# A change to a kernel

A Trainium2 kernel in raw Bass. Each change is traced through the code before it is run; then its result is given, and at the end why.

## The inputs

From the reference program:

~~~python
kernel_name = 'mk_early_fusion_d4_tok_img1024_r4_73052e'
~~~

The reference program's inputs, by name, type and shape:

~~~text
x: float32 [32, 3, 96, 96]
txt: float32 [32, 77, 256]
L0_tok_W: float32 [256, 768]
L0_tok_b: float32 [256]
L0_tok_cls_token: float32 [1, 1, 256]
L0_tok_pos_embedding: float32 [1, 37, 256]
L0_attn_Wq: float32 [256, 256]
L0_attn_Wk: float32 [256, 256]
L0_attn_Wv: float32 [256, 256]
L0_attn_Wp: float32 [256, 256]
L0_attn_bp: float32 [256]
L0_attn_Wr: float32 [16, 16, 128]
L0_attn_br: float32 [16, 128]
L0_ffn_gate_w: float32 [8, 256]
L0_ffn_gate_b: float32 [8]
L0_ffn_expert_bias: float32 [8]
L0_ffn_w1: float32 [8, 256, 1024]
L0_ffn_b1: float32 [8, 1024]
L0_ffn_w2: float32 [8, 1024, 256]
L0_ffn_b2: float32 [8, 256]
L1_attn_w_q: float32 [256, 256]
L1_attn_s_q: float32 []
L1_attn_b_q: float32 [256]
L1_attn_w_k: float32 [256, 256]
L1_attn_s_k: float32 []
L1_attn_b_k: float32 [256]
L1_attn_w_v: float32 [256, 256]
L1_attn_s_v: float32 []
L1_attn_b_v: float32 [256]
L1_attn_w_o: float32 [256, 256]
L1_attn_s_o: float32 []
L1_attn_b_o: float32 [256]
L1_ffn_attn_norm_w: float32 [256]
L1_ffn_ffn_norm_w: float32 [256]
L1_ffn_wq: float32 [256, 256]
L1_ffn_wk: float32 [64, 256]
L1_ffn_wv: float32 [64, 256]
L1_ffn_wo: float32 [256, 256]
L1_ffn_gate_w: float32 [8, 256]
L1_ffn_expert_w: float32 [8, 256, 256]
L2_attn_Wq: float32 [256, 256]
L2_attn_Wf: float32 [256, 256]
L2_attn_Wi: float32 [256, 256]
L2_attn_Wo: float32 [256, 256]
L2_ffn_w_gate: float32 [1024, 256]
L2_ffn_w_up: float32 [1024, 256]
L2_ffn_w_down: float32 [256, 1024]
L3_attn_Wq: float32 [256, 256]
L3_attn_Wk: float32 [256, 256]
L3_attn_Wv: float32 [256, 256]
L3_attn_Wo: float32 [256, 256]
L3_attn_lambda_q1: float32 [8]
L3_attn_lambda_k1: float32 [8]
L3_attn_lambda_q2: float32 [8]
L3_attn_lambda_k2: float32 [8]
L3_attn_subln_w: float32 [16]
L3_ffn_gate_w: float32 [8, 256]
L3_ffn_w1: float32 [8, 256, 256]
L3_ffn_w2: float32 [8, 256, 256]
~~~

## The kernel

This version passes the check below. Parts that the changes do not touch are left out, as marked.

~~~python
import math
from contextlib import ExitStack
import numpy as np
import concourse.bass as bass
# ... lines 5 to 10 stand in the diff
P = 128
NI = 96
PATCH = 16
NPATCH = (NI // PATCH) ** 2
CLS = 1 + NPATCH
NTXT = 77
T = CLS + NTXT
B = 32
D = 256
KD = D // P
G = 4
NG = B // G
N = G * T
H = 16
DH = D // H
E = 8
FF = 1024
KT = 3 * PATCH * PATCH // P
BANK = 512
ROUND = 1.5 * 2.0 ** 23
def flat(ap):
    return ap.rearrange("p a b -> p (a b)")
class Link:
    def __init__(self, eng, sem, i=0, per=0):
        self.eng, self.sem, self.base, self.per, self.n = eng, sem, i * per, per, 0
    def after(self, ins):
        ins.then_inc(self.sem, 1)
        self.n += 1
        self.eng.wait_ge(self.sem, self.base + self.n)
    def end(self):
        assert self.per in (0, self.n), (self.per, self.n)
class Core:
    def __init__(self, nc, stack):
        self.nc, self.in_use = nc, []
        self.resid = self.sb(stack, "resid", [P, B, D])
        self.moments = self.sb(stack, "moments", [P, B, 2])
        self.rstd = self.sb(stack, "rstd", [P, B])
        self.ident = self.sb(stack, "ident", [P, P])
        self.ones = self.sb(stack, "ones", [P, P])
    def sb(self, stack, name, shape, dt=F32):
        return stack.enter_context(self.nc.sbuf_tensor(name, shape, dt))
    def banks(self, stack, name, n, dt=F32):
        return stack.enter_context(self.nc.psum_tensor(name, [P, n, BANK], dt))
    def sems(self, names, phase):
        made = [self.nc.alloc_semaphore(f"{phase}_{n}") for n in names.split()]
        self.in_use += made
        return made
# ... lines 58 to 69 left out
def stats(eng, link, six, tiles):
    eng.memset(six[0:1, 0, 8:9], 0.0)
    for n, (src, _) in enumerate(tiles):
        last = eng.bn_stats(six[:T, n, 0:6], src)
# ... lines 74 to 76 left out
        last = eng.bn_aggr(six[:T, n, 6:8], six[:T, n, 0:6])
    link.after(last)
    eng.memset(six[0:1, 0, 8:9], 0.0)
    for n, (_, dst) in enumerate(tiles):
        last = eng.tensor_copy(dst, six[:T, n, 6:8])
    return last
def constants(c):
    (zero, made) = c.sems("zero made", "const")
    with c.nc.Block() as block:
        @block.vector
        def _(dve):
            dve.memset(c.ones[:], 1.0)
        @block.gpsimd
        def _(pool):
            pool.memset(c.ident[:], 0.0).then_inc(zero, 1)
            pool.wait_ge(zero, 1)
            pool.affine_select(out=c.ident[:], in_=c.ident[:], compare_op=ALU.not_equal, fill=1.0,
                               base=0, pattern=[[-1, P]], channel_multiplier=1).then_inc(made, 1)
            pool.wait_ge(made, 1)
def inverse_deviation(c, eps, ph):
    added, rooted, inverted = c.sems("added rooted inverted", ph + "_rstd")
    with c.nc.Block() as block:
        @block.vector
        def _(dve):
            dve.tensor_scalar(c.rstd[:T, :], c.moments[:T, :, 1], eps, None, ALU.add).then_inc(added, 1)
            dve.wait_ge(rooted, 1)
            dve.reciprocal(c.rstd[:T, :], c.rstd[:T, :]).then_inc(inverted, 1)
            dve.wait_ge(inverted, 1)
        @block.scalar
        def _(act):
            act.wait_ge(added, 1)
            act.activation(c.rstd[:T, :], c.rstd[:T, :], ACT.Sqrt).then_inc(rooted, 1)
def tokens(c, a):
    nc = c.nc
    with ExitStack() as st:
        patches = c.sb(st, "patches", [P, 2, KT, G, CLS])
        weight = c.sb(st, "tok_w", [P, KT, D])
        base = c.sb(st, "tok_base", [P, D])
        first = c.sb(st, "tok_first", [P, D])
        six = c.sb(st, "tok_six", [P, G, 9])
        acc = c.banks(st, "tok_acc", 4)
        (text_in, fixed_in, cls_in, patch_in0, patch_in1, summed, based, acc_free, link_s) = c.sems(
# ... lines 119 to 122 left out
            def _(sp):
                sp.dma_start(weight[:], a["tok_w"]).then_inc(fixed_in, 16)
                sp.dma_start(base[:CLS, :], a["tok_pos"]).then_inc(fixed_in, 16)
                sp.dma_start(first[:CLS, :], row(a["tok_b"], CLS)).then_inc(fixed_in, 16)
                sp.wait_ge(fixed_in, 48)
                sp.dma_start(first[0:1, :], a["tok_cls"]).then_inc(cls_in, 16)
                with sp.Fori(0, NG // 2) as i:
                    for u in range(2):
                        sp.wait_ge(summed, 2 * i + u + 1)
                        sp.dma_start(patches[:, u], a["patches"][bass.ds(2 * i + u, 1)].rearrange(
                            "a p k g c -> p (a k) g c")).then_inc(patch_in[u], 16)
            @block.scalar
            def _(act):
                act.dma_start(c.resid[CLS:T, :, :], a["txt"]).then_inc(text_in, 16)
# ... lines 137 to 176 left out
        def _(sp):
            sp.dma_start(out.rearrange("b t d -> t b d"), c.resid[:T, :, :]).then_inc(stored, 16)
            sp.wait_ge(stored, 16)
def normalize(dve, c, z, g, scale=None):
    for j in range(G):
        b = G * g + j
        last = dve.tensor_scalar(z[:T, j, :], c.tile(b), c.mean(b),
                                 c.scale(b) if scale is None else scale[:T, bass.ds(b, 1)],
                                 ALU.subtract, ALU.mult)
    return last
# ... lines 187 to 197 left out
def token_product(pe, out, xt, weight, bias=None, ones=None):
# ... lines 199 to 206 left out
def add_to_residual(dve, c, y, g):
    for j in range(G):
        b = G * g + j
        last = dve.tensor_tensor(c.tile(b), y[:T, j // 2, j % 2 * D:(j % 2 + 1) * D], c.tile(b), ALU.add)
    return last
def tile_stats(dve, c, link, six, g):
    return stats(dve, link, six, [(c.tile(G * g + j), flat(c.moments[:T, bass.ds(G * g + j, 1), :]))
# ... lines 214 to 219 left out
def random_feature_attention(c, a):
    nc = c.nc
    inverse_deviation(c, 1e-5, "rff")
    with ExitStack() as st:
# ... lines 224 to 231 left out
        zt = c.sb(st, "rff_zt", [P, KD, N])
# ... lines 233 to 245 left out
        six = c.sb(st, "rff_six", [P, G, 9])
# ... lines 247 to 255 left out
        with nc.Block() as block:
            @block.sync
            def _(sp):
                for w, name in ((wq, "rff_wq"), (wk, "rff_wk"), (wv, "rff_wv"), (wp, "rff_wp"),
                                (br, "rff_br"), (bp, "rff_bp")):
                    sp.dma_start(w[:], a[name]).then_inc(w_in, 16)
                sp.wait_ge(cleared, 1)
                for s in range(P // DH):
                    sp.dma_start(wr[DH * s:DH * (s + 1), s:H:P // DH, :], a["rff_wr"][:, s:H:P // DH, :])\
                      .then_inc(wr_in, 16)
            @block.tensor
            def _(pe):
# ... lines 268 to 271 left out
                with pe.Fori(0, NG) as g:
# ... lines 273 to 321 left out
                    token_product(pe, pp[:, 0:2], ot, wp, bp, c.ones).then_inc(y_sum, 1)
            @block.scalar
            def _(act):
                act.sem_inc(waves_ready, 2)
                act.wait_ge(fixed, 1)
                with act.Fori(0, NG) as g:
                    act.wait_ge(zt_sum, g + 1)
                    act.activation(zt[:], pg[:, :, :N], ACT.Copy).then_inc(zt_ready, 1)
# ... lines 330 to 345 left out
            def _(dve):
                dve.memset(wr[:], 0.0).then_inc(cleared, 1)
# ... lines 348 to 350 left out
                dve.wait_ge(w_in, 96)
# ... lines 352 to 359 left out
                dve.sem_inc(done, 1)
                dve.sem_inc(pair_ready, 2)
                with dve.Fori(0, NG) as g:
                    link = Link(dve, link_s, g, H + 5)
                    normalize(dve, c, z, g).then_inc(z_ready, 1)
# ... lines 365 to 377 left out
                    for h in range(H):
# ... lines 379 to 381 left out
                        link.after(dve.tensor_scalar(rounded[:, h % 2], angle, br[:, h:h + 1], ROUND,
                                                     ALU.add, ALU.add))
                        last = dve.scalar_tensor_tensor(less[:, h % 2], rounded[:, h % 2], ROUND, angle,
                                                        ALU.subtract, ALU.subtract)
                        last.then_inc(less_ready, 1)
                        if h % 4 == 2 and h >= 6:
                            keep_mix(h // 4 - 1)
                        if h >= 1:
                            keep_pair(h - 1)
                    keep_pair(H - 1)
                    keep_mix(H // 4 - 1)
                    dve.wait_ge(mix_ready, 4 * g + 4)
                    link.after(dve.tensor_scalar(inverse[:T], mixed[:T, :, :, DH], 1e-6 * RFF, None, ALU.add))
                    link.after(dve.reciprocal(inverse[:T], inverse[:T]))
                    dve.tensor_tensor(o[:T].rearrange("p j (h d) -> p h j d", h=H), mixed[:T, :, :, 0:DH],
                                      inverse[:T].unsqueeze(3).to_broadcast([T, H, G, DH]), ALU.mult)\
                       .then_inc(o_ready, 1)
                    dve.wait_ge(y_sum, g + 1)
                    link.after(add_to_residual(dve, c, pp[:, 0:2], g))
# ... lines 401 to 409 stand in the diff
    with ExitStack() as st:
        wg = c.sb(st, r.ph + "_wg", [P, KD, E])
        extra = c.sb(st, r.ph + "_extra", [P, 2, E])
        norm = c.sb(st, r.ph + "_norm", [P, KD])
        z = c.sb(st, r.ph + "_z", [P, 2, G, D])
        zt = c.sb(st, r.ph + "_zt", [P, 2, KD, N])
        pt = c.banks(st, r.ph + "_pt", 4)
        pl = c.banks(st, r.ph + "_pl", 2)
        (w_in, z_ready, zt_sum, zt_ready, copied, logits_sum, logits_ready, link_s) = c.sems(
            "w_in z_ready zt_sum zt_ready copied logits_sum logits_ready link", r.ph + "_gather")
        names = [w_gate] + list(gate_biases) + ([w_norm] if w_norm else [])
        with nc.Block() as block:
            @block.sync
            def _(sp):
                sp.dma_start(wg[:], a[w_gate]).then_inc(w_in, 16)
                for n, name in enumerate(gate_biases):
                    sp.dma_start(extra[:T, n, :], row(a[name], T)).then_inc(w_in, 16)
                if w_norm:
                    sp.dma_start(norm[:], a[w_norm]).then_inc(w_in, 16)
            @block.tensor
            def _(pe):
                pe.sem_inc(zt_sum, 2)
                pe.sem_inc(logits_sum, 2)
                pe.wait_ge(w_in, 16 * len(names))
                with pe.Fori(0, NG // 2) as i:
                    for u in range(2):
                        n = 2 * i + u
                        pe.wait_ge(z_ready, n + 1)
                        pe.wait_ge(zt_ready, n + 1)
                        to_features(pe, c, pt[:, 2 * u:2 * u + 2], z[:, u]).then_inc(zt_sum, 1)
                        pe.wait_ge(zt_ready, n + 3)
                        pe.wait_ge(logits_ready, n + 1)
                        for j in range(G):
                            for k in range(KD):
                                last = pe.matmul(pl[:T, u, j * E:(j + 1) * E], zt[:, u, k, j * T:(j + 1) * T],
                                                 wg[:, k, :], start=k == 0, stop=k == KD - 1)
                        last.then_inc(logits_sum, 1)
            @block.scalar
            def _(act):
                act.sem_inc(zt_ready, 2)
                act.wait_ge(w_in, 16 * len(names))
                with act.Fori(0, NG // 2) as i:
                    for u in range(2):
# ... lines 453 to 459 stand in the diff
                        last.then_inc(zt_ready, 1)
            @block.gpsimd
            def _(pool):
                pool.sem_inc(copied, 2)
# ... lines 464 to 471 stand in the diff
                dve.wait_ge(w_in, 16 * len(names))
                link = Link(dve, link_s)
                def logits(n, u):
                    dve.wait_ge(logits_sum, n + 3)
                    dst = r.share[:T, bass.ds(G * n, G), :]
                    src = pl[:T, u, :G * E].rearrange("p (j e) -> p j e", j=G)
                    bias = [extra[:T, m:m + 1, :].to_broadcast([T, G, E]) for m in range(len(gate_biases))]
                    if bias:
                        dve.tensor_tensor(dst, src, bias[0], ALU.add).then_inc(logits_ready, 1)
                        dve.wait_ge(logits_ready, n + 3)
                        for m in bias[1:]:
                            dve.tensor_tensor(dst, dst, m, ALU.add)
                    else:
                        dve.tensor_scalar(dst, src, 0.0, None, ALU.add).then_inc(logits_ready, 1)
# ... lines 486 to 491 stand in the diff
def ranks(dve, link, r, above, tie, before, rank):
    mine = r.share[:T].unsqueeze(3).to_broadcast([T, B, E, E])
    other = r.share[:T].unsqueeze(2).to_broadcast([T, B, E, E])
    dve.tensor_tensor(above[:T], other, mine, ALU.is_gt)
    link.after(dve.tensor_tensor(tie[:T], other, mine, ALU.is_equal))
    link.after(dve.tensor_tensor(tie[:T], tie[:T],
                                 before[:T].unsqueeze(1).to_broadcast([T, B, E, E]), ALU.mult))
    link.after(dve.tensor_tensor(above[:T], above[:T], tie[:T], ALU.add))
    link.after(dve.tensor_reduce(rank[:T], above[:T], AX.X, ALU.add))
def lower_index(pool, made, before):
    pool.memset(before[:], 1.0).then_inc(made, 1)
# ... lines 503 to 561 stand in the diff
    flat_share = r.share[:T].rearrange("p b e -> p (b e)")
    with ExitStack() as st:
        w1 = c.sb(st, r.ph + "_w1", [P, 2, KD, nf * P])
        w2 = c.sb(st, r.ph + "_w2", [P, 2, nf, D])
        b1 = c.sb(st, r.ph + "_b1", [P, 2, nf])
        loads = 3 if bias else 2
        inner = c.sb(st, r.ph + "_inner", [P, 2, nf, N])
        ph = c.banks(st, r.ph + "_ph", 4)
        py = c.banks(st, r.ph + "_py", 4)
        (w_in0, w_in1, inner_sum, inner_ready, y_sum, added) = c.sems(
            "w_in0 w_in1 inner_sum inner_ready y_sum added", r.ph + "_experts")
        w_in = (w_in0, w_in1)
        with nc.Block() as block:
            @block.sync
            def _(sp):
                with sp.Fori(0, E // 2) as i:
                    for v in range(2):
                        sp.wait_ge(y_sum, NG * (2 * i + v + 1))
                        sp.dma_start(w1[:, v], a[w1n][bass.ds(2 * i + v, 1)].rearrange(
                            "a p k f -> p (a k) f")).then_inc(w_in[v], 16)
                        if bias:
                            sp.dma_start(b1[:, v], a[bias][bass.ds(2 * i + v, 1)].rearrange(
                                "a p f -> p (a f)")).then_inc(w_in[v], 16)
                        sp.dma_start(w2[:, v], a[w2n][bass.ds(2 * i + v, 1)].rearrange(
                            "a p k f -> p (a k) f")).then_inc(w_in[v], 16)
            @block.tensor
            def _(pe):
                pe.sem_inc(y_sum, 2 * NG)
                with pe.Fori(0, E // 2) as i:
                    for v in range(2):
                        with pe.Fori(0, NG // 2) as q:
                            for u in range(2):
                                n = NG * (2 * i + v) + 2 * q + u
                                if u == 0:
                                    pe.wait_ge(w_in[v], 16 * loads * (i + 1))
                                for f in range(nf):
                                    bank = (nf * u + f) % 4
                                    pe.wait_ge(inner_ready, nf * n + f + 1)
                                    for k in range(KD):
                                        last = pe.matmul(ph[:, bank, :N], w1[:, v, k, f * P:(f + 1) * P],
                                                         r.zt[:, k, bass.ds(N * (2 * q + u), N)],
                                                         start=k == 0, stop=k == KD - 1)
                                    last.then_inc(inner_sum, 1)
                                pe.wait_ge(added, n + 1)
                                for j in range(G):
                                    for f in range(nf):
                                        if j == 0:
                                            pe.wait_ge(inner_ready, nf * n + f + 5)
# ... lines 610 to 612 left out
                                last.then_inc(y_sum, 1)
            @block.scalar
            def _(act):
                act.sem_inc(inner_ready, 4)
                with act.Fori(0, E // 2) as i:
                    for v in range(2):
                        with act.Fori(0, NG // 2) as q:
                            for u in range(2):
                                n = NG * (2 * i + v) + 2 * q + u
                                if bias and u == 0:
                                    act.wait_ge(w_in[v], 16 * loads * (i + 1))
                                act.wait_ge(y_sum, 2 * NG + n - 1)
                                for f in range(nf):
                                    act.wait_ge(inner_sum, nf * n + f + 1)
                                    act.activation(inner[:, u, f, :], ph[:, (nf * u + f) % 4, :N], func,
                                                   bias=b1[:, v, f:f + 1] if bias else 0.0).then_inc(inner_ready, 1)
            @block.vector
            def _(dve):
                dve.sem_inc(added, 2)
                with dve.Fori(0, E // 2) as i:
                    for v in range(2):
                        with dve.Fori(0, NG // 2) as q:
                            for u in range(2):
                                n = NG * (2 * i + v) + 2 * q + u
                                dve.wait_ge(y_sum, 2 * NG + n + 1)
                                dve.wait_ge(added, n + 2)
                                for j in range(G):
                                    b = G * (2 * q + u) + j
                                    last = dve.scalar_tensor_tensor(
                                        c.tile(b), py[:T, 2 * u + j // 2, j % 2 * D:(j % 2 + 1) * D],
                                        flat_share[:, bass.ds(E * b + 2 * i + v, 1)], c.tile(b),
                                        ALU.mult, ALU.add)
                                last.then_inc(added, 1)
def all_stats(c, ph):
    with ExitStack() as st:
        six = c.sb(st, ph + "_six", [P, G, 9])
        link_s, done = c.sems("link done", ph + "_stats")
        with c.nc.Block() as block:
            @block.vector
            def _(dve):
                dve.sem_inc(done, 1)
                with dve.Fori(0, NG) as g:
                    link = Link(dve, link_s, g, 2)
                    dve.wait_ge(done, g + 1)
                    tile_stats(dve, c, link, six, g).then_inc(done, 1)
                    link.end()
# ... lines 659 to 670 stand in the diff
        self.ph, self.dm, self.kv, self.scale, self.causal = ph, dm, kv, scale, causal
        self.affine, self.norm, self.differential, self.keep = affine, norm, differential, keep
NX = 16
LAMBDA_INIT = 0.8 - 0.6 * math.exp(-0.3 * 12)
LARGEST = float(np.finfo(np.float32).max)
def softmax_attention(c, a, s):
    nc = c.nc
    ph, dm = s.ph, s.dm
    maps = D // dm
    nr = G * maps // NX
    nh = P // dm
    share = maps // H
    with ExitStack() as st:
# ... lines 684 to 697 left out
        scale2 = c.sb(st, ph + "_scale2", [P, B])
        z = c.sb(st, ph + "_z", [P, G, D])
        zt = c.sb(st, ph + "_zt", [P, KD, N])
# ... lines 701 to 706 left out
        pt = c.sb(st, ph + "_pt", [P, 2, NX, T])
# ... lines 708 to 713 left out
        six = c.sb(st, ph + "_six", [P, G, 9])
# ... lines 715 to 717 left out
        (w_in, own_made, fixed, prep_s, lam_sum, lam_exp, z_ready, zt_sum, zt_ready, qk_sum, qk_ready, v_sum,
         v_ready, masked, score_sum, less_ready, exp_ready, turned, kept, mix_sum, mix_ready, square_ready,
         root_ready, o_ready, ot_sum, ot_ready, y_sum, done, link_s) = c.sems(
# ... lines 721 to 738 left out
        with nc.Block() as block:
            @block.sync
            def _(sp):
                for dst, src in loads:
                    sp.dma_start(dst, src).then_inc(w_in, 16)
            @block.gpsimd
            def _(pool):
                pool.memset(own[:], 1.0).then_inc(own_made, 1)
                pool.memset(future[:], 0.0).then_inc(own_made, 1)
                pool.tensor_copy(identh[:], c.ident[:]).then_inc(own_made, 1)
                pool.wait_ge(own_made, 3)
                pool.affine_select(out=own[:], in_=own[:], compare_op=ALU.is_ge, fill=0.0, base=0,
                                   pattern=[[-dm, nh]], channel_multiplier=1).then_inc(own_made, 1)
                pool.affine_select(out=future[:], in_=future[:], compare_op=ALU.is_ge, fill=-1e30, base=0,
                                   pattern=[[0, 4], [-1, T]], channel_multiplier=1).then_inc(own_made, 1)
                pool.wait_ge(own_made, 5)
                pool.affine_select(out=own[:], in_=own[:], compare_op=ALU.is_ge, fill=0.0, base=dm - 1,
                                   pattern=[[dm, nh]], channel_multiplier=-1).then_inc(own_made, 1)
# ... lines 757 to 769 left out
            def _(pe):
                pe.sem_inc(score_sum, 2)
                pe.sem_inc(mix_sum, 2)
                pe.wait_ge(w_in, 16 * len(loads))
                pe.wait_ge(own_made, 6)
                with pe.Fori(0, NG) as g:
                    pe.wait_ge(z_ready, g + 1)
# ... lines 777 to 801 left out
                    def turn(n, q):
# ... lines 803 to 840 left out
            def _(act):
# ... lines 842 to 848 left out
                with act.Fori(0, NG) as g:
# ... lines 850 to 855 left out
                    for n, dst in enumerate((qt, kt)):
                        for m in range(KD):
                            if s.affine:
                                last = act.activation(dst[:, m, :], ps[:, 2 * n + m, :N], ACT.Identity,
                                                      bias=fore[:, n, m:m + 1], scale=factors[:, n:n + 1])
# ... lines 861 to 1005 left out
def weigh_two(c, r):
    with ExitStack() as st:
        above, tie = (c.sb(st, f"two_{n}", [P, B, E, E]) for n in ("above", "tie"))
        rank, taken = (c.sb(st, f"two_{n}", [P, B, E]) for n in ("rank", "taken"))
        before = c.sb(st, "two_before", [P, E, E])
        most, total = (c.sb(st, f"two_{n}", [P, B]) for n in ("most", "total"))
        made, link_s, less_ready, exp_ready = c.sems("made link less_ready exp_ready", "two")
        with c.nc.Block() as block:
            @block.gpsimd
            def _(pool):
                lower_index(pool, made, before)
            @block.scalar
            def _(act):
                act.wait_ge(less_ready, 1)
                act.activation(r.share[:T], r.share[:T], ACT.Exp).then_inc(exp_ready, 1)
# ... lines 1021 to 1035 left out
def linear_experts(c, r, a, name):
# ... lines 1037 to 1039 left out
    with ExitStack() as st:
        w = c.sb(st, r.ph + "_w", [P, KD, E * D])
        py = c.banks(st, r.ph + "_py", 8)
        w_in, y_sum, added = c.sems("w_in y_sum added", r.ph + "_experts")
        with nc.Block() as block:
            @block.sync
            def _(sp):
                sp.dma_start(w[:], a[name]).then_inc(w_in, 16)
            @block.tensor
            def _(pe):
                pe.wait_ge(w_in, 16)
                with pe.Fori(0, E) as e:
                    for n in range(pairs):
                        pe.wait_ge(added, pairs * e + n + 1)
                        for j in range(2):
                            b = 2 * n + j
                            for k in range(KD):
                                last = pe.matmul(py[:T, n % 8, j * D:(j + 1) * D], r.zt[:, k, b * T:(b + 1) * T],
                                                 w[:, k, bass.ds(D * e, D)], start=k == 0, stop=k == KD - 1)
                        last.then_inc(y_sum, 1)
# ... lines 1060 to 1072 left out
def grouped_block(c, a):
    inverse_deviation(c, 1e-5, "gqa")
    with ExitStack() as st:
        inner = c.sb(st, "gqa_inner", [P, B, D])
# ... lines 1077 to 1080 left out
            def _(dve):
                dve.tensor_tensor(c.rstd[:T, :], c.moments[:T, :, 0], c.moments[:T, :, 0], ALU.mult).then_inc(squared, 1)
                dve.wait_ge(squared, 1)
                dve.tensor_tensor(c.moments[:T, :, 1], c.moments[:T, :, 1], c.rstd[:T, :], ALU.add)\
                   .then_inc(squared, 1)
                dve.wait_ge(squared, 2)
# ... lines 1087 to 1102 left out
def route_by_threshold(c, r):
    nc = c.nc
    with ExitStack() as st:
        above, tie = (c.sb(st, f"cap_{n}", [P, B, E, E]) for n in ("above", "tie"))
        rank, value, at_least, equal = (c.sb(st, f"cap_{n}", [P, B, E]) for n in ("rank", "value", "at_least", "equal"))
        places, runs, totals = (c.sb(st, f"cap_{n}", [P, E, B]) for n in ("places", "runs", "totals"))
        before = c.sb(st, "cap_before", [P, E, E])
        earlier = c.sb(st, "cap_earlier", [P, P])
        most = c.sb(st, "cap_most", [P, B])
        count, level, step, trial, room = (c.sb(st, f"cap_{n}", [P, E]) for n in ("count", "level", "step", "trial", "room"))
        pc = c.banks(st, "cap_pc", 3)
        made, link_s, less_ready, exp_ready, counted, summed, counted2, summed2, marked, prefixed, scan_s = c.sems(
            "made link less_ready exp_ready counted summed counted2 summed2 marked prefixed scan", "cap")
# ... lines 1116 to 1120 left out
            def _(pool):
                lower_index(pool, made, before)
                pool.memset(earlier[:], 1.0).then_inc(made, 1)
                pool.wait_ge(made, 3)
                pool.affine_select(out=earlier[:], in_=earlier[:], compare_op=ALU.is_gt, fill=0.0, base=0,
                                   pattern=[[1, P]], channel_multiplier=-1).then_inc(made, 1)
            @block.scalar
            def _(act):
                act.wait_ge(less_ready, 1)
                act.activation(r.share[:T], r.share[:T], ACT.Exp).then_inc(exp_ready, 1)
            @block.tensor
            def _(pe):
                with pe.Fori(0, steps) as i:
                    pe.wait_ge(counted, i + 1)
                    pe.matmul(pc[:, 0, :E], c.ones[:T, :], count[:T, :], start=True, stop=True).then_inc(summed, 1)
                pe.wait_ge(counted2, 1)
                pe.matmul(pc[:, 0, :E], c.ones[:T, :], count[:T, :], start=True, stop=True).then_inc(summed2, 1)
                pe.wait_ge(made, 4)
                pe.wait_ge(marked, 1)
                marks = equal[:T].rearrange("p b e -> p (b e)")
                pe.matmul(pc[:T, 1, :B * E], earlier[:T, :T], marks, start=True, stop=True)
                pe.matmul(pc[:T, 2, :B * E], c.ones[:T, :T], marks, start=True, stop=True).then_inc(prefixed, 1)
# ... lines 1143 to 1218 left out
        zt = c.sb(st, "gla_zt", [P, KD, N])
        rows = c.sb(st, "gla_rows", [P, G, 2, D])
        high, total = (c.sb(st, f"gla_{n}", [P, G * 2]) for n in ("high", "total"))
        v = c.sb(st, "gla_v", [P, G, D])
        fall = c.sb(st, "gla_fall", [P, G, D])
        after = c.sb(st, "gla_after", [P, G, D])
# ... lines 1225 to 1232 left out
        six = c.sb(st, "gla_six", [P, G, 9])
# ... lines 1234 to 1245 left out
            def _(sp):
                for dst, name in ((wqf[:, :, :D], "gla_wq"), (wqf[:, :, D:], "gla_wf"), (wv[:], "gla_wv"),
                                  (wo[:], "gla_wo")):
                    sp.dma_start(dst, a[name]).then_inc(w_in, 16)
# ... lines 1250 to 1429 left out
        xt = c.sb(st, "bit_xt", [P, KD, N], BF16)
        size, grid, back, back2 = (c.sb(st, f"bit_{n}", [P, G]) for n in ("size", "grid", "back", "back2"))
        swish = c.sb(st, "bit_swish", [P, 2, FF])
        inner = c.sb(st, "bit_inner", [P, 2, FF])
# ... lines 1434 to 1436 left out
        six = c.sb(st, "bit_six", [P, G, 9])
# ... lines 1438 to 1440 left out
        py = c.banks(st, "bit_py", 2)
# ... lines 1442 to 1447 left out
            def _(sp):
                for n, name in enumerate(("bit_gate", "bit_up", "bit_down")):
                    sp.dma_start(w[:, n, :], a[name].rearrange("p k f -> p (k f)")).then_inc(w_in, 16)
# ... lines 1451 to 1474 left out
                    def turn(j):
                        pe.wait_ge(i_ready, G * g + j + 1)
                        pe.wait_ge(it_ready, G * g + j + 1)
                        for f in range(NF):
                            last = pe.transpose(pi[:, 0, f * P:f * P + T], ih[:T, j % 2, f * P:(f + 1) * P],
                                                identh[:T, :T])
                        last.then_inc(it_sum, 1)
# ... lines 1482 to 1645 left out
~~~

## The check

Each version is built for the chip and then run in the instruction-level simulator with its race detector on. The run must end, and the outputs must be finite and agree with the reference within bounds. A version can fail by a data race, a semaphore race, a deadlock, NaN or inf, wrong values, a read of memory that it has not written, or a refusal by the build. The simulator fills memory that was never written with NaN and refuses most reads of bytes that still belong to an earlier tile. The race detector takes semaphore waits and drains, with what follows from them, as order. Queue order serves between TensorE's matmuls and transposes, except in the row-tile case below; on another engine it does not order a compute instruction's write after an earlier compute instruction's read, whatever the distance. It also counts as data races, when nothing orders them, two engines on one PSUM bank and 32-partition quadrant, reads included; two matmuls from different row tiles of one tiling mode into one bank and quadrant; and two Pool instructions in which different Q7 cores both read or both write the same 16 partitions, the cores being counted from each operand's start partition. A wait on an engine's compute instruction covers its earlier compute instructions. Most reads of SBUF or PSUM bytes last written under another tensor's name are refused, padding included.

## Change 1, to the kernel above

~~~diff
--- before.py
+++ after.py
@@ -5,6 +5,7 @@
 from concourse import mybir
 F32 = mybir.dt.float32
 BF16 = mybir.dt.bfloat16
+I32 = mybir.dt.int32
 ALU = mybir.AluOpType
 ACT = mybir.ActivationFunctionType
 AX = mybir.AxisListType
@@ -401,9 +402,12 @@
                     tile_stats(dve, c, link, six, g).then_inc(done, 1)
                     link.end()
 class Routing:
-    def __init__(self, c, st, ph):
-        self.ph = ph
-        self.zt = c.sb(st, ph + "_zta", [P, KD, B * T])
+    def __init__(self, c, st, ph, rows=False):
+        self.ph, self.rows = ph, rows
+        if rows:
+            self.z = c.sb(st, ph + "_zr", [P, B, D])
+        else:
+            self.zt = c.sb(st, ph + "_zta", [P, KD, B * T])
         self.share = c.sb(st, ph + "_share", [P, B, E])
 def gather_tokens(c, r, z_of, w_gate, gate_biases, w_norm, a):
     nc = c.nc
@@ -453,7 +457,8 @@
                         n = 2 * i + u
                         act.wait_ge(zt_sum, n + 3)
                         act.wait_ge(logits_sum, n + 1)
-                        act.wait_ge(copied, n + 1)
+                        if not r.rows:
+                            act.wait_ge(copied, n + 1)
                         for k in range(KD):
                             last = act.activation(zt[:, u, k, :], pt[:, 2 * u + k, :N], ACT.Copy,
                                                   scale=norm[:, k:k + 1] if w_norm else 1.0)
@@ -464,8 +469,12 @@
                 with pool.Fori(0, NG // 2) as i:
                     for u in range(2):
                         n = 2 * i + u
-                        pool.wait_ge(zt_ready, n + 3)
-                        pool.tensor_copy(r.zt[:, :, bass.ds(N * n, N)], zt[:, u]).then_inc(copied, 1)
+                        if r.rows:
+                            pool.wait_ge(z_ready, n + 1)
+                            pool.tensor_copy(r.z[:T, bass.ds(G * n, G), :], z[:T, u]).then_inc(copied, 1)
+                        else:
+                            pool.wait_ge(zt_ready, n + 3)
+                            pool.tensor_copy(r.zt[:, :, bass.ds(N * n, N)], zt[:, u]).then_inc(copied, 1)
             @block.vector
             def _(dve):
                 dve.sem_inc(logits_ready, 2)
@@ -486,6 +495,8 @@
                 with dve.Fori(0, NG // 2) as i:
                     for u in range(2):
                         dve.wait_ge(zt_sum, 2 * i + u + 1)
+                        if r.rows:
+                            dve.wait_ge(copied, 2 * i + u + 1)
                         z_of(dve, z[:, u], 2 * i + u).then_inc(z_ready, 1)
                     for u in range(2):
                         logits(2 * i + u, u)
@@ -503,59 +514,233 @@
     pool.wait_ge(made, 1)
     pool.affine_select(out=before[:], in_=before[:], compare_op=ALU.is_gt, fill=0.0, base=0,
                        pattern=[[1, E], [-1, E]], channel_multiplier=0).then_inc(made, 1)
-def route_first(c, r, a):
-    nc = c.nc
+S = 256
+NS = S // P
+NB = (B * T + E * (S - 1)) // S
+SMALLEST = 0.5 - 0.5 / S
+class Dispatch:
+    def __init__(self, c, st, ph):
+        self.slot = c.sb(st, ph + "_slot", [P, B], I32)
+        self.expert = c.sb(st, ph + "_expert", [1, NB], I32)
+        self.x = c.nc.dram_tensor(ph + "_xd", (NB * S, D), F32, kind="Internal").ap()
+        self.y = c.nc.dram_tensor(ph + "_yd", (NB * S, D), F32, kind="Internal").ap()
+def route_first(c, r, d):
     with ExitStack() as st:
         above, tie = (c.sb(st, f"first_{n}", [P, B, E, E]) for n in ("above", "tie"))
-        rank = c.sb(st, "first_rank", [P, B, E])
+        rank, chosen, place = (c.sb(st, f"first_{n}", [P, B, E]) for n in ("rank", "chosen", "place"))
+        runs, totals, places = (c.sb(st, f"first_{n}", [P, E, B]) for n in ("runs", "totals", "places"))
         before = c.sb(st, "first_before", [P, E, E])
-        b2 = c.sb(st, "first_b2", [G * E, G, D])
-        chosen = c.sb(st, "first_chosen", [G * E, 2, T])
+        earlier = c.sb(st, "first_earlier", [P, P])
+        blocks, start, end, total = (c.sb(st, f"first_{n}", [P, E]) for n in ("blocks", "start", "end", "total"))
+        number = c.sb(st, "first_number", [1, NB], I32)
+        block_of = c.sb(st, "first_block_of", [1, NB])
+        passed = c.sb(st, "first_passed", [1, NB, E])
+        slot = c.sb(st, "first_slot", [P, B])
+        zero = c.sb(st, "first_zero", [P, D])
         pc = c.banks(st, "first_pc", 2)
-        py = c.banks(st, "first_py", 4)
-        (b2_in, cleared, made, link_s, shared, turned, kept, y_sum, added) = c.sems(
-            "b2_in cleared made link shared turned kept y_sum added", "first")
-        with nc.Block() as block:
+        (made, link_s, shared, prefixed, zero_made, cleared, slotted, sent) = c.sems(
+            "made link shared prefixed zero_made cleared slotted sent", "first")
+        with c.nc.Block() as block:
             @block.sync
             def _(sp):
-                sp.wait_ge(cleared, 1)
-                for j in range(G):
-                    sp.dma_start(b2[j * E:(j + 1) * E, j, :], a["top1_b2"]).then_inc(b2_in, 16)
+                sp.wait_ge(zero_made, 1)
+                sp.dma_start(d.x.rearrange("(p a) f -> p a f", p=P),
+                             zero[:].unsqueeze(1).to_broadcast([P, NB * NS, D])).then_inc(cleared, 16)
             @block.gpsimd
             def _(pool):
-                pool.memset(b2[:], 0.0).then_inc(cleared, 1)
+                pool.memset(zero[:], 0.0).then_inc(zero_made, 1)
                 lower_index(pool, made, before)
+                pool.memset(earlier[:], 1.0).then_inc(made, 1)
+                pool.wait_ge(made, 3)
+                pool.affine_select(out=earlier[:], in_=earlier[:], compare_op=ALU.is_gt, fill=0.0, base=0,
+                                   pattern=[[1, P]], channel_multiplier=-1).then_inc(made, 1)
+                pool.iota(number[:], [[1, NB]], base=0, channel_multiplier=0).then_inc(made, 1)
+                pool.wait_ge(cleared, 16)
+                pool.wait_ge(slotted, 1)
+                for b in range(B):
+                    pool.indirect_dma_start(d.x, bass.IndirectOffsetOnAxis(ap=d.slot[:T, b:b + 1], axis=0),
+                                            r.z[:T, b, :], None).then_inc(sent, 16)
+                pool.wait_ge(sent, 16 * B)
+            @block.tensor
+            def _(pe):
+                pe.wait_ge(made, 4)
+                pe.wait_ge(shared, 1)
+                marks = chosen[:T].rearrange("p b e -> p (b e)")
+                pe.matmul(pc[:T, 0, :B * E], earlier[:T, :T], marks, start=True, stop=True)
+                pe.matmul(pc[:T, 1, :B * E], c.ones[:T, :T], marks, start=True, stop=True).then_inc(prefixed, 1)
             @block.vector
             def _(dve):
                 link = Link(dve, link_s)
-                dve.wait_ge(made, 2)
+                dve.wait_ge(made, 5)
+                dve.memset(runs[:], 1.0)
+                link.after(dve.tensor_copy(block_of[:], number[:]))
                 ranks(dve, link, r, above, tie, before, rank)
-                dve.tensor_scalar(r.share[:T], rank[:T], 0.0, None, ALU.is_equal).then_inc(shared, 1)
-                for g in range(NG):
-                    dve.wait_ge(turned, g + 1)
-                    if g >= 2:
-                        dve.wait_ge(y_sum, g - 1)
-                    dve.tensor_copy(chosen[:, g % 2, :], pc[:G * E, g % 2, :T]).then_inc(kept, 1)
-                    dve.wait_ge(y_sum, g + 1)
-                    add_to_residual(dve, c, py[:, 2 * (g % 2):2 * (g % 2) + 2], g).then_inc(added, 1)
+                dve.memset(runs[:, :, 0:1], 0.0)
+                dve.tensor_scalar(chosen[:T], rank[:T], 0.0, None, ALU.is_equal).then_inc(shared, 1)
+                dve.wait_ge(prefixed, 1)
+                link.after(dve.tensor_copy(totals[:T], pc[:T, 1, :B * E].rearrange("p (b e) -> p e b", e=E)))
+                link.after(dve.tensor_tensor_scan(places[:T].rearrange("p e b -> p (e b)"),
+                                                  runs[:T].rearrange("p e b -> p (e b)"),
+                                                  totals[:T].rearrange("p e b -> p (e b)"), 0.0, ALU.mult, ALU.add))
+                link.after(dve.tensor_copy(total[:T, :], places[:T, :, B - 1]))
+                link.after(dve.tensor_tensor(places[:T], places[:T], totals[:T], ALU.subtract))
+                link.after(dve.tensor_scalar(blocks[:T, :], total[:T, :], 1.0 / S, SMALLEST, ALU.mult, ALU.add))
+                link.after(dve.tensor_scalar(blocks[:T, :], blocks[:T, :], ROUND, None, ALU.add))
+                link.after(dve.tensor_scalar(blocks[:T, :], blocks[:T, :], ROUND, None, ALU.subtract))
+                link.after(dve.tensor_tensor(above[:T, 0], before[:T],
+                                             blocks[:T, :].unsqueeze(1).to_broadcast([T, E, E]), ALU.mult))
+                link.after(dve.tensor_reduce(start[:T, :], above[:T, 0], AX.X, ALU.add))
+                dve.tensor_tensor(end[:T, :], start[:T, :], blocks[:T, :], ALU.add)
+                link.after(dve.tensor_tensor(place[:T], places[:T].rearrange("p e b -> p b e"),
+                                             pc[:T, 0, :B * E].rearrange("p (b e) -> p b e", e=E), ALU.add))
+                link.after(dve.tensor_scalar(start[:T, :], start[:T, :], float(S), None, ALU.mult))
+                link.after(dve.tensor_tensor(place[:T], place[:T],
+                                             start[:T, :].unsqueeze(1).to_broadcast([T, B, E]), ALU.add))
+                link.after(dve.tensor_tensor(place[:T], place[:T], chosen[:T], ALU.mult))
+                link.after(dve.tensor_reduce(slot[:T, :], place[:T], AX.X, ALU.add))
+                dve.tensor_copy(d.slot[:T, :], slot[:T, :]).then_inc(slotted, 1)
+                link.after(dve.tensor_tensor(passed[:], block_of[:].unsqueeze(2).to_broadcast([1, NB, E]),
+                                             end[0:1, :].unsqueeze(1).to_broadcast([1, NB, E]), ALU.is_ge))
+                link.after(dve.tensor_reduce(block_of[:], passed[:], AX.X, ALU.add))
+                link.after(dve.tensor_scalar(block_of[:], block_of[:], float(E - 1), None, ALU.min))
+                dve.tensor_copy(d.expert[:], block_of[:])
+def expert_blocks(c, d, a):
+    nf = FF // P
+    with ExitStack() as st:
+        x = c.sb(st, "blocks_x", [P, 2, NS, D])
+        xt = c.sb(st, "blocks_xt", [P, 2, KD, S])
+        w1 = c.sb(st, "blocks_w1", [P, 2, KD, FF])
+        w2 = c.sb(st, "blocks_w2", [P, 2, nf, D])
+        b1 = c.sb(st, "blocks_b1", [P, 2, nf])
+        b2 = c.sb(st, "blocks_b2", [P, 2, D])
+        inner = c.sb(st, "blocks_inner", [P, 2, nf, S])
+        y = c.sb(st, "blocks_y", [P, 2, NS, D])
+        pt = c.banks(st, "blocks_pt", 2)
+        ph = c.banks(st, "blocks_ph", 4)
+        py = c.banks(st, "blocks_py", 2)
+        (x_in0, x_in1, w_in0, w_in1, turned, xt_ready, inner_sum, inner_ready, y_sum, y_ready, y_out0,
+         y_out1) = c.sems("x_in0 x_in1 w_in0 w_in1 turned xt_ready inner_sum inner_ready y_sum y_ready "
+                          "y_out0 y_out1", "top1_blocks")
+        x_in, w_in, y_out = (x_in0, x_in1), (w_in0, w_in1), (y_out0, y_out1)
+        x_blocks, y_blocks = (t.rearrange("(k s p) f -> k p s f", s=NS, p=P) for t in (d.x, d.y))
+        with c.nc.Block() as block:
+            @block.sync
+            def _(sp):
+                with sp.Fori(0, NB // 2) as i:
+                    for u in range(2):
+                        k = 2 * i + u
+                        sp.wait_ge(turned, k + 1)
+                        sp.dma_start(x[:, u], x_blocks[bass.ds(k, 1)].rearrange(
+                            "a p s f -> p (a s) f")).then_inc(x_in[u], 16)
+                        e = sp.value_load(d.expert[0:1, bass.ds(k, 1)], min_val=0, max_val=E - 1)
+                        sp.wait_ge(y_ready, k + 1)
+                        sp.dma_start(w1[:, u], a["top1_w1"][bass.ds(e, 1)].rearrange(
+                            "a p k f -> p (a k) f")).then_inc(w_in[u], 16)
+                        sp.dma_start(b1[:, u], a["top1_b1"][bass.ds(e, 1)].rearrange(
+                            "a p f -> p (a f)")).then_inc(w_in[u], 16)
+                        sp.dma_start(w2[:, u], a["top1_w2"][bass.ds(e, 1)].rearrange(
+                            "a p k f -> p (a k) f")).then_inc(w_in[u], 16)
+                        sp.dma_start(b2[:, u], a["top1_b2"][bass.ds(e, 1)].to_broadcast([P, D])).then_inc(
+                            w_in[u], 16)
             @block.tensor
             def _(pe):
-                pe.wait_ge(shared, 1)
-                pe.wait_ge(b2_in, 16 * G)
+                pe.sem_inc(turned, 2)
+                def turn(k, u, i):
+                    pe.wait_ge(x_in[u], 16 * (i + 1))
+                    pe.wait_ge(xt_ready, k + 1)
+                    for m in range(KD):
+                        for s in range(NS):
+                            last = pe.transpose(pt[:, u, m * S + s * P:m * S + (s + 1) * P],
+                                                x[:, u, s, m * P:(m + 1) * P], c.ident[:])
+                    last.then_inc(turned, 1)
+                with pe.Fori(0, NB // 2) as i:
+                    for u in range(2):
+                        k = 2 * i + u
+                        turn(k, u, i)
+                        pe.wait_ge(xt_ready, k + 3)
+                        pe.wait_ge(w_in[u], 64 * (i + 1))
+                        for f in range(nf):
+                            if f % 2 == 0:
+                                pe.wait_ge(inner_ready, nf // 2 * k + f // 2 + 1)
+                            for m in range(KD):
+                                last = pe.matmul(ph[:, f // 2, f % 2 * S:(f % 2 + 1) * S],
+                                                 w1[:, u, m, f * P:(f + 1) * P], xt[:, u, m, :],
+                                                 start=m == 0, stop=m == KD - 1)
+                            if f % 2 == 1:
+                                last.then_inc(inner_sum, 1)
+                        pe.wait_ge(y_ready, k + 1)
+                        for s in range(NS):
+                            for f in range(nf):
+                                if s == 0 and f % 2 == 0:
+                                    pe.wait_ge(inner_ready, nf // 2 * k + f // 2 + 5)
+                                last = pe.matmul(py[:, u, s * D:(s + 1) * D],
+                                                 inner[:, u, f, s * P:(s + 1) * P], w2[:, u, f, :],
+                                                 start=f == 0, stop=f == nf - 1)
+                        last.then_inc(y_sum, 1)
+            @block.scalar
+            def _(act):
+                act.sem_inc(inner_ready, 4)
+                with act.Fori(0, NB // 2) as i:
+                    for u in range(2):
+                        k = 2 * i + u
+                        act.wait_ge(w_in[u], 64 * (i + 1))
+                        act.wait_ge(y_ready, k + 1)
+                        for f in range(0, nf, 2):
+                            act.wait_ge(inner_sum, nf // 2 * k + f // 2 + 1)
+                            act.activation(inner[:, u, f, :], ph[:, f // 2, :S], ACT.Relu, bias=b1[:, u, f:f + 1])
+                            act.activation(inner[:, u, f + 1, :], ph[:, f // 2, S:], ACT.Relu,
+                                           bias=b1[:, u, f + 1:f + 2]).then_inc(inner_ready, 1)
+            @block.vector
+            def _(dve):
+                dve.sem_inc(xt_ready, 2)
+                dve.sem_inc(y_ready, 2)
+                with dve.Fori(0, NB // 2) as i:
+                    for u in range(2):
+                        k = 2 * i + u
+                        dve.wait_ge(turned, k + 3)
+                        dve.tensor_scalar(xt[:, u].rearrange("p m t -> p (m t)"), pt[:, u, :], 0.0, None,
+                                          ALU.add).then_inc(xt_ready, 1)
+                        dve.wait_ge(y_sum, k + 1)
+                        dve.wait_ge(y_out[u], 16 * i)
+                        for s in range(NS):
+                            last = dve.tensor_tensor(y[:, u, s, :], py[:, u, s * D:(s + 1) * D], b2[:, u], ALU.add)
+                        last.then_inc(y_ready, 1)
+            @block.gpsimd
+            def _(pool):
+                with pool.Fori(0, NB // 2) as i:
+                    for u in range(2):
+                        k = 2 * i + u
+                        pool.wait_ge(y_ready, k + 3)
+                        pool.dma_start(y_blocks[bass.ds(k, 1)].rearrange("a p s f -> p (a s) f"),
+                                       y[:, u]).then_inc(y_out[u], 16)
+                for u in range(2):
+                    pool.wait_ge(y_out[u], 16 * (NB // 2))
+def collect_rows(c, d, ph):
+    with ExitStack() as st:
+        y = c.sb(st, ph + "_row", [P, 2, G, D])
+        six = c.sb(st, ph + "_rsix", [P, G, 9])
+        fetched0, fetched1, link_s, done = c.sems("fetched0 fetched1 link done", ph + "_collect")
+        fetched = (fetched0, fetched1)
+        with c.nc.Block() as block:
+            @block.gpsimd
+            def _(pool):
                 for g in range(NG):
                     if g >= 2:
-                        pe.wait_ge(kept, g - 1)
-                    pe.transpose(pc[:G * E, g % 2, :T],
-                                 r.share[:T, G * g:G * (g + 1), :].rearrange("p j e -> p (j e)"),
-                                 c.ident[:T, :T]).then_inc(turned, 1)
-                    pe.wait_ge(kept, g + 1)
-                    if g >= 2:
-                        pe.wait_ge(added, g - 1)
-                    for m in range(2):
-                        last = pe.matmul(py[:T, 2 * (g % 2) + m, :], chosen[:, g % 2, :],
-                                         b2[:, 2 * m:2 * m + 2, :].rearrange("p j d -> p (j d)"),
-                                         start=True, stop=True)
-                    last.then_inc(y_sum, 1)
+                        pool.wait_ge(done, g - 1)
+                    for j in range(G):
+                        pool.indirect_dma_start(y[:T, g % 2, j, :], None, d.y, bass.IndirectOffsetOnAxis(
+                            ap=d.slot[:T, G * g + j:G * g + j + 1], axis=0)).then_inc(fetched[g % 2], 16)
+            @block.vector
+            def _(dve):
+                link = Link(dve, link_s)
+                for g in range(NG):
+                    if g >= 1:
+                        dve.wait_ge(done, g)
+                    dve.wait_ge(fetched[g % 2], 16 * G * (g // 2 + 1))
+                    tiles = c.resid[:T, G * g:G * (g + 1), :]
+                    link.after(dve.tensor_tensor(tiles, y[:T, g % 2], tiles, ALU.add))
+                    stats(dve, link, six, [(c.resid[:T, G * g + j, :], c.moments[:T, G * g + j, :])
+                                           for j in range(G)]).then_inc(done, 1)
 def experts(c, r, a, names, nf, func, bias):
     nc = c.nc
     w1n, w2n = names
@@ -659,12 +844,14 @@
 def top1_experts(c, a):
     inverse_deviation(c, 1e-5, "top1")
     with ExitStack() as st:
-        r = Routing(c, st, "top1")
-        gather_tokens(c, r, lambda dve, z, g: normalize(dve, c, z, g), "top1_wg",
-                      ("top1_gate_b", "top1_expert_bias"), None, a)
-        route_first(c, r, a)
-        experts(c, r, a, ("top1_w1", "top1_w2"), FF // P, ACT.Relu, "top1_b1")
-    all_stats(c, "top1")
+        d = Dispatch(c, st, "top1")
+        with ExitStack() as st2:
+            r = Routing(c, st2, "top1", rows=True)
+            gather_tokens(c, r, lambda dve, z, g: normalize(dve, c, z, g), "top1_wg",
+                          ("top1_gate_b", "top1_expert_bias"), None, a)
+            route_first(c, r, d)
+        expert_blocks(c, d, a)
+        collect_rows(c, d, "top1")
 class Attention:
     def __init__(self, ph, dm=DH, kv=H, scale=DH ** -0.5, causal=False, affine=False, norm=None,
                  differential=False, keep=None):
~~~

### Trace

Step 1. The hunks in order.
- Header: adds `I32`.
- `Routing`: `rows=True` allocates `z [P,B,D]` in place of `zt`.
- `gather_tokens`, scalar: the `copied` wait is skipped for rows.
- `gather_tokens`, gpsimd: copies `z[:T, u]` to `r.z` after `z_ready`.
- `gather_tokens`, vector: waits `copied` before rewriting `z`.
- New `S`, `NS`, `NB`, `SMALLEST` and `Dispatch` (SBUF `slot`, `expert`; DRAM `x`, `y`).
- `route_first`: computes slots and block experts, clears `d.x`, scatters rows.
- `expert_blocks`: new pipeline, 2+4+2 PSUM banks, twelve semaphores.
- `collect_rows`: gathers rows, adds them to the residual, takes stats.
- `top1_experts`: rewired, `all_stats` dropped for this layer.

Step 2. Constants. T = 114, B = 32, so 3648 tokens. `NB` = (3648 + 2040)//256 = 22, an even number, and no split over 8 experts needs more than 22 blocks. DRAM tensors have 5632 rows. Rounding: n = 0 gives 0.498, so 0; n = 1 gives 0.50195, so 1; n = 256 gives 1.498, so 1; n = 257 gives 1.50195, so 2. The two `ROUND` instructions are separate writes, which give an integer.

Step 3. Gather. Can the vector engine overwrite `z[:, u]` under the Pool copy? `copied` starts at 2. At n = 2 it must reach 3, which is the copy of n = 0; at n = 7 it must reach 8, the copy of n = 5. The copy itself waits `z_ready` n+1. PE's old read stays guarded by `zt_sum`. Does scalar still need `copied`? Pool no longer reads `zt`, and PE's reads of n-2 are covered by `logits_sum` n+1, which starts at 2. Other callers keep `rows=False` and `r.zt`. Since `w_norm` is None, `z` carries the same values as `zt`.

Step 4. `made` in `route_first`. `lower_index` gives 1 and 2, the `earlier` memset 3, its select 4, iota 5. Pool waits 3 before the select. PE waits 4 and vector waits 5, so all constants are complete. `earlier[k,i]` is 1 where i > k, so the product is an exclusive prefix over partitions.

Step 5. Vector chain. `runs` is set to 1, then linked; its first column is zeroed later, and the later wait on `prefixed` follows `chosen`, which comes after it. The scan restarts at each expert, since runs is 0 at b = 0. `total` is taken from the inclusive places and linked before `places` is reduced by `totals`. `above[:T, 0]` was last read by the linked rank reduction. `start[i]` sums blocks j < i, because `before[i,j]` is i > j. `end` is not linked, yet the following linked `place` instruction covers it before `start` is scaled in place. Each add has at most one PSUM input. `place` times `chosen` leaves one term per token, an integer below 5632, exact in fp32.

Step 6. Expert table. Block k counts experts whose `end` is at most k, clamped to 7. Unused blocks read expert 7 on zero rows, harmless. `d.expert` is written last with no increment. Is it complete when the next block's `value_load` reads it? The block exit is not printed. `constants` likewise leaves the `c.ones` memset without an increment, and PE reads it in later blocks; that is evidence of a drain at block end, though the line itself is unseen.

Step 7. Scatter. The clear writes 128 × 44 rows, all 5632, and Pool waits `cleared` 16 and `slotted` 1. Then 32 scatters are in flight, with distinct rows, since slot = expert start + earlier tiles + earlier partitions. The Trainium skill's DMA page requires unique indices within one DMA; each has 114 distinct ones. Nothing orders the scatters among themselves, so the only question is whether the detector takes the real rows or the whole `d.x`. By real rows nothing overlaps. The final wait of 512 covers every increment. `r.z` rows come from an earlier block.

Step 8. `expert_blocks` loads. SP at k waits `turned` k+1 (starts 2): k = 2 needs turn 0, which frees `x[:, 0]`. Weights wait `y_ready` k+1: k = 2 needs block 0 fully finished, hence PE, scalar and the bias read too. Per-slot `w_in[u]` gets four times 16, waited as 64(i+1); last trip 704. No later increment can enter before both waiting engines have passed. `x_in[u]` is likewise separated by `turned`.

Step 9. PE. `turn` at k waits `xt_ready` k+1, so `pt` bank u is drained of k-2. Four transposes fill columns 0 to 511. Vector's `xt` write at k waits `turned` k+3; PE issued it after the k-2 matmuls, and a wait covers earlier instructions. For `ph`, k = 0 waits 1 to 4 against a start of 4; k = 1, f = 0 waits 5, the scalar release of bank 0. Bank f//2 holds two halves; the first half's group closes before the second starts, so clearing its bits loses nothing. Second stage waits 4k + f/2 + 5, exactly activation pair f/2. `py` bank u waits for `y_ready` of k-2; each half sums 8 terms before the next.

Step 10. Scalar, vector, output. Scalar rewrites `inner[:, u]` only after `y_ready` of k-2. Vector waits `y_sum` k+1 and `y_out[u]` 16i; Pool stores k at `y_ready` k+3, which is after block k. At k = 21 it needs 24 = 2+22. Does a cycle arise? Block k+2's weights depend on block k only, and nothing in k depends on k+2. Pool drains both `y_out` at 176, so all 5632 rows of `d.y` exist.

Step 11. Space. PSUM is 8 banks. SBUF here adds about 64 KiB to about 34 KiB of core tensors; routing holds far less than the limit. GpSimd touches no PSUM.

Step 12. `collect_rows`. Pool at g = 2 waits `done` 1, freeing slot 0; vector waits 64, 64, 128, and so on to 256. Vector at g waits `done` g, so `six` is reusable. The residual add is linked before `bn_stats`. Lines 74 to 76 are left out but unchanged. The stats replace `all_stats`, and the routing weight was 1 before, so no factor is lost; b2 is now added in `y`.

Step 13. Remaining operands. `a["top1_b2"]` has 8 rows of 256; a row broadcast to 128 partitions is a legal source. The register-offset `value_load` and semaphore total depend on builder parts not printed.

Step 14. No fault was followed to failure. The riskiest new access is the set of 32 unordered scatters to `d.x`; distinct slots from `link.after(dve.tensor_reduce(slot[:T, :], place[:T], AX.X, ALU.add))` and `pool.wait_ge(cleared, 16)` close it. The forecast is a pass, with a residual chance of a data race if that detector is coarse.

Verdict before the run: it passes the check (chance of passing: 75 in 100).

### Result

The version passed the check.

## Why change 1 passed

A near version failed with a data race:

~~~text
RaceCondition: Single-core race (core 0)
WRITE(first_places) without proper synchronization with prior op READ(first_places) which is DVE instruction #869, but this WRITE is only synchronized with DVE instructions through #868.
Prior Instruction I-1897 : DVE TensorCopy wait:S[first_link]>=7 out=[dt.float32@first_total_set:[[8, 114], [1, 8]]] in=[dt.float32@first_places_set+31:[[256, 114], [32, 8]]] 
Current Instruction I-1898 : DVE TensorTensor out=[dt.float32@first_places_set:[[256, 114], [1, 256]]] in=[dt.float32@first_places_set:[[256, 114], [1, 256]], dt.float32@first_totals_set:[[256, 114], [1, 256]]] op=AluOpType.subtract  update:S[first_link]++1
~~~

From that version to this one:

~~~diff
--- before.py
+++ after.py
@@ -583,5 +583,5 @@
                                                   runs[:T].rearrange("p e b -> p (e b)"),
                                                   totals[:T].rearrange("p e b -> p (e b)"), 0.0, ALU.mult, ALU.add))
-                dve.tensor_copy(total[:T, :], places[:T, :, B - 1])
+                link.after(dve.tensor_copy(total[:T, :], places[:T, :, B - 1]))
                 link.after(dve.tensor_tensor(places[:T], places[:T], totals[:T], ALU.subtract))
                 link.after(dve.tensor_scalar(blocks[:T, :], total[:T, :], 1.0 / S, SMALLEST, ALU.mult, ALU.add))
@@ -695,6 +695,4 @@
                 dve.sem_inc(xt_ready, 2)
                 dve.sem_inc(y_ready, 2)
-                dve.sem_inc(y_out0, 16)
-                dve.sem_inc(y_out1, 16)
                 with dve.Fori(0, NB // 2) as i:
                     for u in range(2):
@@ -704,5 +702,5 @@
                                           ALU.add).then_inc(xt_ready, 1)
                         dve.wait_ge(y_sum, k + 1)
-                        dve.wait_ge(y_out[u], 16 * (i + 1))
+                        dve.wait_ge(y_out[u], 16 * i)
                         for s in range(NS):
                             last = dve.tensor_tensor(y[:, u, s, :], py[:, u, s * D:(s + 1) * D], b2[:, u], ALU.add)
@@ -717,5 +715,5 @@
                                        y[:, u]).then_inc(y_out[u], 16)
                 for u in range(2):
-                    pool.wait_ge(y_out[u], 16 * (NB // 2 + 1))
+                    pool.wait_ge(y_out[u], 16 * (NB // 2))
 def collect_rows(c, d, ph):
     with ExitStack() as st:
~~~

The tightest place is the in-place update of `places`. `total` takes the last column of the inclusive sums, and the next instruction overwrites all of `places` with `places - totals`.

In this version `link.after(dve.tensor_copy(total[:T, :], places[:T, :, B - 1]))` makes the vector engine wait for the copy before the subtract. The near version had the bare `dve.tensor_copy`. Its message names that pair: I-1897 reads `first_places_set+31` with step 32 and count 8, and I-1898 writes the whole of `first_places_set`, synchronized only through #868 while the read is #869. The wait `first_link>=7` on I-1897 recounts: one link for `block_of`, four in `ranks`, one for `totals`, one for the scan.

The deciding rule comes from the check's text and the message: outside TensorE, queue order does not order a compute instruction's write after an earlier compute instruction's read.

The other differences concern `y_out`. Here it starts at 0, and `dve.wait_ge(y_out[u], 16 * i)` asks for the store of two blocks earlier: 0 at k = 0 and 16 at k = 2. The final wait is 16 × 11 = 176. The message does not concern these lines.

The trace in hindsight. Step 5 decided it: `total` is "linked before `places` is reduced by `totals`", which is exactly the near version's missing order. 

Recounted and matching: 5688 // 256 = 22, 704 for `w_in`, 176 for `y_out`, 512 for `sent`, 256 for `fetched`.

Step 6 inferred a drain at the block's end from `constants`, without a printed line. Step 13 left `value_load` to unprinted builder parts, and step 12 relied on left-out lines of `stats`. The pass settles these for the check. It also settles step 7's doubt whether the detector would object to 32 unordered scatters into `d.x`. For the chip it settles none of them.

To carry over. When a new chain on the vector engine rewrites a tensor in place, check that every earlier read of it, even a small strided copy into another tensor, is waited on before the overwrite.
